# An indirect DMA round trip of one residual tile and a register-addressed matmul added at the end of the kernel

A Trainium2 kernel in raw Bass, reviewed for correctness before it was run.

## The reference

~~~python
import numpy as np
import jax
import jax.numpy as jnp
def _softmax(x, axis=-1):
    return jax.nn.softmax(x, axis=axis)
def _gelu(x):
    return jax.nn.gelu(x, approximate=True)
def _silu(x):
    return jax.nn.silu(x)
def _sigmoid(x):
    return jax.nn.sigmoid(x)
def _layernorm(x, axis=-1, eps=1e-05):
    m = jnp.mean(x, axis=axis, keepdims=True)
    v = jnp.var(x, axis=axis, keepdims=True)
    return (x - m) / jnp.sqrt(v + eps)
def _scatter_add(tgt, idx, src, axis=0):
    return tgt.at[idx].add(src)
def _segment_sum(src, seg, n):
    return jax.ops.segment_sum(src, seg, n)
kernel_name = 'mk_hybrid_d1_jaxref_r8_ea57d9'
def setup_inputs(seed: int=0):
    np.random.seed(seed)
    _w = jnp.asarray
    def _L0_attn_a_setup():
        import math
        import jax, jax.numpy as jnp
        import numpy as np
        D_MODEL = 128
        D_STATE = 64
        BATCH = 8
        SEQLEN = 256
        def _reference_tuple_inner(x, log_Lam_real, Lam_imag, B_real, B_imag, C_real, C_imag, D, log_dt, W_out, b_out):
            B, L, H = x.shape
            N = log_Lam_real.shape[0]
            dt = jnp.exp(log_dt)
            Lam_r = -jnp.exp(log_Lam_real)
            mag = jnp.exp(Lam_r * dt)
            Lbar_r = mag * jnp.cos(Lam_imag * dt)
            Lbar_i = mag * jnp.sin(Lam_imag * dt)
            Bu_r = jnp.einsum('blh,nh->bln', x, dt * B_real)
            Bu_i = jnp.einsum('blh,nh->bln', x, dt * B_imag)
            def step(carry, bu):
                sr, si = carry
                bur, bui = bu
                nr = Lbar_r * sr - Lbar_i * si + bur
                ni = Lbar_r * si + Lbar_i * sr + bui
                return ((nr, ni), (nr, ni))
            sr0 = jnp.zeros((B, N), dtype=x.dtype)
            si0 = jnp.zeros((B, N), dtype=x.dtype)
            (sr, si), (SR, SI) = jax.lax.scan(step, (sr0, si0), (jnp.swapaxes(Bu_r, 0, 1), jnp.swapaxes(Bu_i, 0, 1)))
            y = jnp.einsum('lbn,hn->blh', SR, C_real) - jnp.einsum('lbn,hn->blh', SI, C_imag) + D * x
            out = y @ W_out.T + b_out
            return (out, (sr, si))
        key = jax.random.key(seed)
        ks = jax.random.split(key, 8)
        x = jax.random.normal(ks[0], (BATCH, SEQLEN, D_MODEL), dtype=jnp.float32)
        log_Lam_real = jnp.log(0.5 * jnp.ones((D_STATE,), dtype=jnp.float32))
        Lam_imag = math.pi * jnp.arange(D_STATE, dtype=jnp.float32)
        B_real = 0.02 * jax.random.normal(ks[1], (D_STATE, D_MODEL), dtype=jnp.float32)
        B_imag = 0.02 * jax.random.normal(ks[2], (D_STATE, D_MODEL), dtype=jnp.float32)
        C_real = 0.02 * jax.random.normal(ks[3], (D_MODEL, D_STATE), dtype=jnp.float32)
        C_imag = 0.02 * jax.random.normal(ks[4], (D_MODEL, D_STATE), dtype=jnp.float32)
        Dp = jnp.ones((D_MODEL,), dtype=jnp.float32)
        log_dt = jnp.zeros((1,), dtype=jnp.float32)
        W_out = 0.02 * jax.random.normal(ks[5], (D_MODEL, D_MODEL), dtype=jnp.float32)
        b_out = jnp.zeros((D_MODEL,), dtype=jnp.float32)
        return {'x': x, 'log_Lam_real': log_Lam_real, 'Lam_imag': Lam_imag, 'B_real': B_real, 'B_imag': B_imag, 'C_real': C_real, 'C_imag': C_imag, 'D': Dp, 'log_dt': log_dt, 'W_out': W_out, 'b_out': b_out}
    _L0_attn_a_in = _L0_attn_a_setup()
    def _L0_attn_b_setup():
        import jax, jax.numpy as jnp
        import numpy as np
        import math
        B, S, D = (4, 128, 128)
        H, DK = (16, 64)
        NUM_BUCKETS, MAX_DIST = (32, 128)
        def _relative_position_bucket(relative_position, num_buckets=NUM_BUCKETS, max_distance=MAX_DIST):
            num_buckets = num_buckets // 2
            buckets = (relative_position > 0).astype(jnp.int32) * num_buckets
            rp = jnp.abs(relative_position)
            max_exact = num_buckets // 2
            is_small = rp < max_exact
            rp_large = max_exact + (jnp.log(jnp.maximum(rp, 1).astype(jnp.float32) / max_exact) / math.log(max_distance / max_exact) * (num_buckets - max_exact)).astype(jnp.int32)
            rp_large = jnp.minimum(rp_large, num_buckets - 1)
            return buckets + jnp.where(is_small, rp, rp_large)
        def compute_bias(rel_bias_table, q_len, k_len):
            ctx = jnp.arange(q_len)[:, None]
            mem = jnp.arange(k_len)[None, :]
            buckets = _relative_position_bucket(mem - ctx)
            values = rel_bias_table[buckets]
            return jnp.transpose(values, (2, 0, 1))
        key = jax.random.key(seed)
        ks = jax.random.split(key, 6)
        return {'hidden_states': jax.random.normal(ks[0], (B, S, D), dtype=jnp.float32), 'Wq': jax.random.normal(ks[1], (D, H * DK), dtype=jnp.float32) * 0.02, 'Wk': jax.random.normal(ks[2], (D, H * DK), dtype=jnp.float32) * 0.02, 'Wv': jax.random.normal(ks[3], (D, H * DK), dtype=jnp.float32) * 0.02, 'Wo': jax.random.normal(ks[4], (H * DK, D), dtype=jnp.float32) * 0.02, 'rel_bias_table': jax.random.normal(ks[5], (NUM_BUCKETS, H), dtype=jnp.float32)}
    _L0_attn_b_in = _L0_attn_b_setup()
    def _L0_ffn_setup():
        import jax, jax.numpy as jnp
        import numpy as np
        TOP_K = 2
        key = jax.random.key(seed)
        k0, k1, k2, k3, k4 = jax.random.split(key, 5)
        B, S, D, H, E = (4, 256, 128, 256, 8)
        x = jax.random.normal(k0, (B, S, D), dtype=jnp.float32)
        router_w = jax.random.normal(k1, (E, D), dtype=jnp.float32) * D ** (-0.5)
        w_gate = jax.random.normal(k2, (E, D, H), dtype=jnp.float32) * D ** (-0.5)
        w_up = jax.random.normal(k3, (E, D, H), dtype=jnp.float32) * D ** (-0.5)
        w_down = jax.random.normal(k4, (E, H, D), dtype=jnp.float32) * H ** (-0.5)
        return {'x': x, 'router_w': router_w, 'w_gate': w_gate, 'w_up': w_up, 'w_down': w_down}
    _L0_ffn_in = _L0_ffn_setup()
    _d = {'L0_attn_a_x': _L0_attn_a_in['x'], 'L0_attn_a_log_Lam_real': _L0_attn_a_in['log_Lam_real'], 'L0_attn_a_Lam_imag': _L0_attn_a_in['Lam_imag'], 'L0_attn_a_B_real': _L0_attn_a_in['B_real'], 'L0_attn_a_B_imag': _L0_attn_a_in['B_imag'], 'L0_attn_a_C_real': _L0_attn_a_in['C_real'], 'L0_attn_a_C_imag': _L0_attn_a_in['C_imag'], 'L0_attn_a_D': _L0_attn_a_in['D'], 'L0_attn_a_log_dt': _L0_attn_a_in['log_dt'], 'L0_attn_a_W_out': _L0_attn_a_in['W_out'], 'L0_attn_a_b_out': _L0_attn_a_in['b_out'], 'L0_attn_b_Wq': _L0_attn_b_in['Wq'], 'L0_attn_b_Wk': _L0_attn_b_in['Wk'], 'L0_attn_b_Wv': _L0_attn_b_in['Wv'], 'L0_attn_b_Wo': _L0_attn_b_in['Wo'], 'L0_attn_b_rel_bias_table': _L0_attn_b_in['rel_bias_table'], 'L0_ffn_router_w': _L0_ffn_in['router_w'], 'L0_ffn_w_gate': _L0_ffn_in['w_gate'], 'L0_ffn_w_up': _L0_ffn_in['w_up'], 'L0_ffn_w_down': _L0_ffn_in['w_down']}
    _x0 = _d['L0_attn_a_x']
    _d['L0_attn_a_x'] = jax.random.normal(jax.random.fold_in(jax.random.key(seed), 1), (4, 512, 128), dtype=_x0.dtype)
    del _x0
    return _d
def reference(L0_attn_a_x, L0_attn_a_log_Lam_real, L0_attn_a_Lam_imag, L0_attn_a_B_real, L0_attn_a_B_imag, L0_attn_a_C_real, L0_attn_a_C_imag, L0_attn_a_D, L0_attn_a_log_dt, L0_attn_a_W_out, L0_attn_a_b_out, L0_attn_b_Wq, L0_attn_b_Wk, L0_attn_b_Wv, L0_attn_b_Wo, L0_attn_b_rel_bias_table, L0_ffn_router_w, L0_ffn_w_gate, L0_ffn_w_up, L0_ffn_w_down):
    def _L0_attn_a_ref(x, log_Lam_real, Lam_imag, B_real, B_imag, C_real, C_imag, D, log_dt, W_out, b_out):
        import math
        import jax, jax.numpy as jnp
        import numpy as np
        D_MODEL = 128
        D_STATE = 64
        BATCH = 8
        SEQLEN = 256
        def _reference_tuple_inner(x, log_Lam_real, Lam_imag, B_real, B_imag, C_real, C_imag, D, log_dt, W_out, b_out):
            B, L, H = x.shape
            N = log_Lam_real.shape[0]
            dt = jnp.exp(log_dt)
            Lam_r = -jnp.exp(log_Lam_real)
            mag = jnp.exp(Lam_r * dt)
            Lbar_r = mag * jnp.cos(Lam_imag * dt)
            Lbar_i = mag * jnp.sin(Lam_imag * dt)
            Bu_r = jnp.einsum('blh,nh->bln', x, dt * B_real)
            Bu_i = jnp.einsum('blh,nh->bln', x, dt * B_imag)
            def step(carry, bu):
                sr, si = carry
                bur, bui = bu
                nr = Lbar_r * sr - Lbar_i * si + bur
                ni = Lbar_r * si + Lbar_i * sr + bui
                return ((nr, ni), (nr, ni))
            sr0 = jnp.zeros((B, N), dtype=x.dtype)
            si0 = jnp.zeros((B, N), dtype=x.dtype)
            (sr, si), (SR, SI) = jax.lax.scan(step, (sr0, si0), (jnp.swapaxes(Bu_r, 0, 1), jnp.swapaxes(Bu_i, 0, 1)))
            y = jnp.einsum('lbn,hn->blh', SR, C_real) - jnp.einsum('lbn,hn->blh', SI, C_imag) + D * x
            out = y @ W_out.T + b_out
            return (out, (sr, si))
        return _reference_tuple_inner(x, log_Lam_real, Lam_imag, B_real, B_imag, C_real, C_imag, D, log_dt, W_out, b_out)[0]
    def _L0_attn_b_ref(hidden_states, Wq, Wk, Wv, Wo, rel_bias_table):
        import jax, jax.numpy as jnp
        import numpy as np
        import math
        B, S, D = (4, 128, 128)
        H, DK = (16, 64)
        NUM_BUCKETS, MAX_DIST = (32, 128)
        def _relative_position_bucket(relative_position, num_buckets=NUM_BUCKETS, max_distance=MAX_DIST):
            num_buckets = num_buckets // 2
            buckets = (relative_position > 0).astype(jnp.int32) * num_buckets
            rp = jnp.abs(relative_position)
            max_exact = num_buckets // 2
            is_small = rp < max_exact
            rp_large = max_exact + (jnp.log(jnp.maximum(rp, 1).astype(jnp.float32) / max_exact) / math.log(max_distance / max_exact) * (num_buckets - max_exact)).astype(jnp.int32)
            rp_large = jnp.minimum(rp_large, num_buckets - 1)
            return buckets + jnp.where(is_small, rp, rp_large)
        def compute_bias(rel_bias_table, q_len, k_len):
            ctx = jnp.arange(q_len)[:, None]
            mem = jnp.arange(k_len)[None, :]
            buckets = _relative_position_bucket(mem - ctx)
            values = rel_bias_table[buckets]
            return jnp.transpose(values, (2, 0, 1))
        b, s, _ = hidden_states.shape
        def heads(x):
            return jnp.transpose(x.reshape(b, s, H, DK), (0, 2, 1, 3))
        q = heads(hidden_states @ Wq)
        k = heads(hidden_states @ Wk)
        v = heads(hidden_states @ Wv)
        scores = jnp.einsum('bhqd,bhkd->bhqk', q, k)
        bias = compute_bias(rel_bias_table, s, s)[None]
        scores = scores + bias
        attn = jax.nn.softmax(scores.astype(jnp.float32), axis=-1).astype(scores.dtype)
        out = jnp.einsum('bhqk,bhkd->bhqd', attn, v)
        out = jnp.transpose(out, (0, 2, 1, 3)).reshape(b, s, H * DK)
        return out @ Wo
    def _L0_ffn_ref(x, router_w, w_gate, w_up, w_down):
        import jax, jax.numpy as jnp
        import numpy as np
        TOP_K = 2
        B, S, D = x.shape
        E = router_w.shape[0]
        xt = x.reshape(-1, D)
        logits = xt @ router_w.T
        topk_vals, topk_idx = jax.lax.top_k(logits, TOP_K)
        g = jax.nn.sigmoid(topk_vals)
        g = g / (g.sum(axis=-1, keepdims=True) + 1e-10)
        out = jnp.zeros_like(xt)
        for e in range(E):
            ge = jnp.sum(jnp.where(topk_idx == e, g, jnp.zeros_like(g)), axis=-1)
            h = jax.nn.silu(xt @ w_gate[e]) * (xt @ w_up[e])
            out = out + ge[:, None] * (h @ w_down[e])
        return out.reshape(B, S, D)
    x = L0_attn_a_x
    x = x + _L0_attn_a_ref(_layernorm(x, axis=-1), L0_attn_a_log_Lam_real, L0_attn_a_Lam_imag, L0_attn_a_B_real, L0_attn_a_B_imag, L0_attn_a_C_real, L0_attn_a_C_imag, L0_attn_a_D, L0_attn_a_log_dt, L0_attn_a_W_out, L0_attn_a_b_out)
    x = x + _L0_ffn_ref(_layernorm(x, axis=-1), L0_ffn_router_w, L0_ffn_w_gate, L0_ffn_w_up, L0_ffn_w_down)
    x = x + _L0_attn_b_ref(_layernorm(x, axis=-1), L0_attn_b_Wq, L0_attn_b_Wk, L0_attn_b_Wv, L0_attn_b_Wo, L0_attn_b_rel_bias_table)
    x = x + _L0_ffn_ref(_layernorm(x, axis=-1), L0_ffn_router_w, L0_ffn_w_gate, L0_ffn_w_up, L0_ffn_w_down)
    return x
_drawn_inputs = setup_inputs
def setup_inputs(seed=0):
    import zlib
    import numpy as np
    out = dict(_drawn_inputs(seed))
    spreads = {'L0_attn_a_log_Lam_real': (-0.6931471824645996, 0.6),
     'L0_attn_a_D': (1.0, 0.2),
     'L0_attn_a_b_out': (0.0, 0.1)}
    factors = {'L0_attn_a_Lam_imag': 64.0, 'L0_attn_b_Wk': 2.75}
    for name, (base, spread) in spreads.items():
        noise = np.random.default_rng([zlib.crc32(name.encode()), seed]).standard_normal(out[name].shape)
        drawn = base * np.exp(spread * noise) if base else spread * noise
        out[name] = jnp.asarray(drawn.astype(out[name].dtype))
    for name, factor in factors.items():
        out[name] = (out[name] * factor).astype(out[name].dtype)
    return out
~~~

## The kernel before

This version passed the check below.

Parts that the change does not touch are left out, as marked.

~~~python
import math
from contextlib import ExitStack
import concourse.bass as bass
from concourse import mybir
import numpy as np
F32 = mybir.dt.float32
F32R = mybir.dt.float32r
U32 = mybir.dt.uint32
ACT = mybir.ActivationFunctionType
ALU = mybir.AluOpType
P = 128
BANK = 512
KB = 256
MAGIC = 1.5 * 2.0**23
GRID = 1.5 * 2.0**10
TWO_PI = 2 * math.pi
TWO_PI_1 = 6.28125
TWO_PI_2 = float(np.float32(round((TWO_PI - TWO_PI_1) * 2**20) / 2**20))
TWO_PI_3 = float(TWO_PI - TWO_PI_1 - TWO_PI_2)
HALF_TURN = 0.5 - 2.0**-25
LN_EPS = 1e-5
RSQRT_START = float(0x5F3759DF)
GATE_EPS = 1e-10
NEG_START = 3.0e38
def build(nc, t, out):
    B, S, D = t["x"].shape
    N = t["ssm_cols"].shape[0] // 2
    E, _, FH = t["w_gate"].shape
    NB, H = t["table"].shape
    DK = t["Wv"].shape[1] // H
    TILES = B * S // P
    QT = S // P
    CH = TILES // QT
    PAIRS = H // 2
    STEPS = H * QT
    MT = FH // P
    EW = 2 * FH + MT * D
    BAND = S + (QT - 1) * P
    PROBS = 4
    O_SLOTS = 5
    SLOTS = B * PAIRS * QT
    T_LAG = 2
    PV_LAG = 6
    HALF = E // 2
    assert D == P and 2 * N == P and 2 * DK == P and S == BANK and MT == 2 and CH == B
    with ExitStack() as ctx:
        def sem(name):
            return ctx.enter_context(nc.semaphore(name))
        def sb(name, shape, dt=F32):
            return ctx.enter_context(nc.sbuf_tensor(name, shape, dt))
        psum = ctx.enter_context(nc.psum_tensor("psum", [P, 8, BANK], F32))
        bank = [psum[:, i, :] for i in range(8)]
        x = sb("x_res", [P, TILES, D])
        xn = sb("x_norm", [P, TILES, D])
        xh = sb("xT_hi", [P, TILES * P], F32R)
        xl = sb("xT_lo", [P, TILES * P], F32R)
        ident = sb("ident", [P, P])
        iota8 = sb("iota8", [P, E])
# ... lines 59 to 66 left out
        def place(at, name, shape, dt=F32):
            with ExitStack() as st:
                if at:
                    st.enter_context(nc.sbuf_tensor(f"{name}_at", [P, at], F32))
                return st.enter_context(nc.sbuf_tensor(name, shape, dt))
        BAND_AT = 0
        QK_AT = H * BAND
        WV_AT = QK_AT + 2 * H * P
        WO_AT = WV_AT + 2 * H * DK
        REST = WO_AT + PAIRS * D
# ... lines 77 to 82 left out
        SETUP = BAND_AT + 28 * KB
        oh = place(SETUP, "onehot", [NB, 2 * BANK])
        bias_row = place(SETUP + 4 * KB, "bias_row", [H, 2 * BANK])
        wqT = place(SETUP + 8 * KB, "wqT", [P, PAIRS, P])
        wkT = place(SETUP + 12 * KB, "wkT", [P, PAIRS, P])
# ... lines 88 to 104 left out
        slots = band[:, :, :].rearrange("p h m -> p (h m)")
        slot = lambda i, n=1: slots[:, i * BANK:(i + n) * BANK]
        times, ang, rnd, absang, cosT, sinT = (slot(i) for i in range(6))
        turn = slot(4, 2).rearrange("p (r s) -> p r s", r=2)
# ... lines 109 to 111 left out
        def expert_buffers(k, hid_hi, hid_lo, hid, silu, y_sum, w_hi, w_lo, w_raw, routing, gate_all):
            n = TILES * E
            return {
                "hid_hi": place(hid_hi, f"hid_hi{k}", [P, 2, MT, BANK], F32R),
                "hid_lo": place(hid_lo, f"hid_lo{k}", [P, 2, MT, BANK], F32R),
                "hid": place(hid, f"hid{k}", [P, 4, MT, BANK]),
                "silu": place(silu, f"silu{k}", [P, MT, BANK]),
                "y_sum": place(y_sum, f"y_sum{k}", [P, CH, BANK]),
                "w_hi": [place(at, f"w_hi{k}{i}", [P, EW], F32R) for i, at in enumerate(w_hi)],
                "w_lo": [place(at, f"w_lo{k}{i}", [P, EW], F32R) for i, at in enumerate(w_lo)],
# ... lines 122 to 124 left out
                "top": place(routing + n, f"top{k}", [P, TILES, E]),
                "topi": place(routing + 2 * n, f"topi{k}", [P, TILES, E], U32),
                "pick": place(routing + 3 * n, f"pick{k}", [P, 2, TILES, E]),
                "gates": place(routing + 5 * n, f"gates{k}", [P, TILES, E]),
# ... lines 129 to 133 left out
        R = lambda kb: REST + kb * KB
        IN_BAND = lambda kb: BAND_AT + kb * KB
        MEM = [
# ... lines 137 to 151 left out
        gates_dram = [nc.dram_tensor(f"gates_{k}", (TILES, E, P), F32, kind="Internal").ap() for k in range(2)]
        bias_dram = nc.dram_tensor("bias_rows", (H, 2 * BANK), F32, kind="Internal").ap()
# ... lines 154 to 186 left out
        LN = [ln_sems(k) for k in range(4)]
        def moe_sems(k):
            names = ("lg", "lc", "rt", "ex", "ld0", "ld1", "sp", "wu", "wd", "g", "u", "sg", "mul", "gm", "hi", "hl", "d",
                     "acc", "gt_in", "gt_t", "gt_c", "gd", "gb", "y", "yt")
            q = {n: sem(f"moe{k}_{n}") for n in names}
            q["bc"] = [[sem(f"moe{k}_bc{par}{c}") for c in range(CH)] for par in range(2)]
            return q
        MOE = [moe_sems(k) for k in range(2)]
        a_p = sem("a_p")
        a_ph = sem("a_ph")
        a_pl = sem("a_pl")
        a_s = sem("a_s")
        a_m = sem("a_m")
        a_e = sem("a_e")
        a_r = sem("a_r")
        a_n = sem("a_n")
        a_t = sem("a_t")
        a_ea = sem("a_ea")
        a_eb = sem("a_eb")
        a_pv = sem("a_pv")
        a_o = sem("a_o")
        a_vp = sem("a_vp")
        a_va = sem("a_va")
        a_vd = sem("a_vd")
        a_wo = sem("a_wo")
        a_x = sem("a_x")
        s_out = sem("s_out")
        def three(pe, dst, lh, ll, rh, rl, start=True, stop=True):
            nc.tensor.matmul(dst, lh, rh, start=start, stop=False)
            nc.tensor.matmul(dst, lh, rl, start=False, stop=False)
            return nc.tensor.matmul(dst, ll, rh, start=False, stop=stop)
        ln_done = [0] * 4
        def ln_link(dve, k, ins):
            ln_done[k] += 1
            ins.then_inc(LN[k]["dve"], 1)
            dve.wait_ge(LN[k]["dve"], ln_done[k])
        def ln_stats(dve, k, c0, c1):
            for n in range(c0 * QT, c1 * QT):
                last = nc.vector.bn_stats(stats[:, n, :], x[:, n, :])
            ln_link(dve, k, last)
        def ln_moments(dve, k, c0, c1):
            for n in range(c0 * QT, c1 * QT):
                last = nc.vector.bn_aggr(mv[:, n, :], stats[:, n, :])
            ln_link(dve, k, last)
        def ln_start(dve, k, c0, c1):
            tiles = slice(c0 * QT, c1 * QT)
            ln_link(dve, k, nc.vector.tensor_scalar(var[:, tiles], mv[:, tiles, 1], LN_EPS, None, ALU.add))
            ln_link(dve, k, nc.vector.tensor_scalar(rstd[:, tiles].bitcast(U32), var[:, tiles].bitcast(U32), -0.5,
                                                    RSQRT_START, ALU.mult, ALU.add))
        def ln_newton(dve, k, c0, c1):
            tiles = slice(c0 * QT, c1 * QT)
            ln_link(dve, k, nc.vector.scalar_tensor_tensor(out=newt[:, tiles], in0=rstd[:, tiles], scalar=-0.5,
# ... lines 239 to 267 left out
        def ln_turn(pe, k, c, home):
            pe.wait_ge(LN[k]["xn"], c + 1)
            for j in range(QT):
                last = nc.tensor.transpose(bank[home][:, j * P:(j + 1) * P], xn[:, c * QT + j, :], ident[:, :])
            last.then_inc(LN[k]["t"], 1)
        def ln_whole(act, k, c, home):
            act.wait_ge(LN[k]["t"], c + 1)
            nc.scalar.copy(xf[:, c * BANK:(c + 1) * BANK], bank[home][:, :]).then_inc(LN[k]["hi"], 1)
        def ln_high(act, k, c, home):
            act.wait_ge(LN[k]["t"], c + 1)
            nc.scalar.copy(xh[:, c * BANK:(c + 1) * BANK], bank[home][:, :]).then_inc(LN[k]["hi"], 1)
        def ln_low(dve, k, c, home):
            dve.wait_ge(LN[k]["hi"], c + 1)
            sl = slice(c * BANK, (c + 1) * BANK)
            nc.vector.tensor_tensor(xl[:, sl], bank[home][:, :], xh[:, sl].bitcast(F32),
                                    ALU.subtract).then_inc(LN[k]["lo"], 1)
        LAG = 2
        STEPS_K = CH * E
        BY_CHUNK = [(0, 0), (0, 1), (1, 0), (1, 1), (0, 2), (0, 3), (1, 2), (1, 3)]
        LAST_CHUNK_LATE = [(0, 0), (0, 1), (1, 0), (1, 1), (0, 2), (1, 2), (2, 0), (2, 1), (0, 3), (1, 3), (2, 2), (2, 3),
                           (3, 0), (3, 1), (3, 2), (3, 3)]
        PAIRWISE = [(0, 0), (1, 0), (0, 1), (1, 1), (0, 2), (1, 2), (0, 3), (1, 3)]
        BY_EXPERT = [(0, 0), (0, 1), (0, 2), (0, 3), (1, 0), (1, 1), (1, 2), (1, 3)]
        def of_pair(i, pair):
            return [(2 * i + odd, c) for odd, c in pair]
        LATER = of_pair(2, BY_EXPERT) + of_pair(3, PAIRWISE)
        ORDER = [of_pair(0, BY_CHUNK) + of_pair(1, BY_EXPERT) + LATER, LAST_CHUNK_LATE + LATER]
        assert HALF == 4 and all(len(set(o)) == len(o) == STEPS_K for o in ORDER)
        FIRST = [[min(s for s in range(STEPS_K) if o[s][0] == e) for e in range(E)] for o in ORDER]
        LAST = [[max(s for s in range(STEPS_K) if o[s][0] == e) for e in range(E)] for o in ORDER]
        W_BUFS = 3
        DEEP = 4
        GATES_STEP = 6
        PIECES = [(0, FH), (FH, 2 * FH), (2 * FH, EW)]
        SPLIT_AT = [[None, None, 4, 7, 10, 14, 17, 20], [None, None, 3, 9, 12, 15, 18, 21]]
        def splits(k, s):
            return [(e, s - SPLIT_AT[k][e]) for e in range(2, E) if 0 <= s - SPLIT_AT[k][e] < 3]
        ROUTED = [[(0, 2), (2, 4)], [(0, 3), (3, 4)]]
        TURN_BANK = [[7, 7], [7, 7]]
        IN_PSUM = [(0, 1, 2, 3), (3,)]
        def route_logits(pe, k, c, home):
            pe.wait_ge(LN[2 * k + 1]["lo"], c + 1)
            pe.wait_ge(s_rw, 1)
            for j in range(QT):
                tok = slice((c * QT + j) * P, (c * QT + j + 1) * P)
                dst, both = bank[home][:, j * 2 * E:(j + 1) * 2 * E], rw[:, :, :].rearrange("p r e -> p (r e)")
                nc.tensor.matmul(dst, xh[:, tok], both, start=True, stop=False)
                last = nc.tensor.matmul(dst, xl[:, tok], both, start=False, stop=True)
            last.then_inc(MOE[k]["lg"], 1)
        def route_turn(pe, k, part):
            c0, c1 = ROUTED[k][part]
            pe.wait_ge(MOE[k]["gt_in"], part + 1)
            nc.tensor.transpose(bank[TURN_BANK[k][part]][0:(c1 - c0) * QT * E, 0:P],
                                MEM[k]["gates"][:, c0 * QT:c1 * QT, :].rearrange("p n e -> p (n e)"),
                                ident[:, :]).then_inc(MOE[k]["gt_t"], 1)
        def route_spread(pe, k, c):
            q = MOE[k]
            part = [c0 <= c < c1 for c0, c1 in ROUTED[k]].index(True)
            pe.wait_ge(q["gt_in"], part + 1)
            if TURN_BANK[k][part] == 4 + c:
                pe.wait_ge(q["gt_c"], part + 1)
            for j in range(QT):
                n = c * QT + j
                last = nc.tensor.transpose(bank[4 + c][:, j * P:(j + 1) * P],
                                           MEM[k]["gates"][:, n, 0:1].to_broadcast([P, P]), ident[:, :])
            last.then_inc(q["gb"], 1)
# ... lines 334 to 339 left out
        def gates_copy(act, k, part):
            c0, c1 = ROUTED[k][part]
            rows = (c1 - c0) * QT * E
            act.wait_ge(MOE[k]["gt_t"], part + 1)
            nc.scalar.copy(MEM[k]["gatesT"][0:rows, part, :],
                           bank[TURN_BANK[k][part]][0:rows, 0:P]).then_inc(MOE[k]["gt_c"], 1)
        ROUTE_LINKS = 12
        route_done = [[0, 0], [0, 0]]
# ... lines 348 to 351 left out
        def route_sum(dve, k, c, home):
            dve.wait_ge(MOE[k]["lg"], c + 1)
            part = [c0 <= c < c1 for c0, c1 in ROUTED[k]].index(True)
            src = bank[home][:, 0:QT * 2 * E].rearrange("p (n r e) -> p n e r", n=QT, r=2)
            last = nc.vector.tensor_reduce(MEM[k]["logits"][:, c * QT:(c + 1) * QT, :], src, mybir.AxisListType.X,
                                           ALU.add)
            if c == ROUTED[k][part][1] - 1:
# ... lines 359 to 372 left out
        def route_weights(dve, k, part):
# ... lines 374 to 378 left out
            dve.wait_ge(MOE[k]["ex"], part + 1)
            link(nc.vector.tensor_scalar(gw, gw, 1.0, None, ALU.add))
            link(nc.vector.reciprocal(gw, gw))
            link(nc.vector.tensor_tensor(gsum, gw[:, :, 0:1], gw[:, :, 1:2], ALU.add))
            link(nc.vector.tensor_scalar(gsum, gsum, GATE_EPS, None, ALU.add))
            link(nc.vector.reciprocal(gsum, gsum))
            link(nc.vector.tensor_tensor(gw, gw, gsum.to_broadcast([P, tiles, 2]), ALU.mult))
# ... lines 386 to 402 left out
        def gate_up(pe, k, s, half):
            q, (e, c) = MOE[k], ORDER[k][s]
            w_hi, w_lo = weights_of(k, e)
            tok = slice(c * BANK, (c + 1) * BANK)
            if half == 0 and s == FIRST[k][e]:
                pe.wait_ge(q["wu"], e + 1)
# ... lines 409 to 412 left out
            for w, name in ((0, "g"), (1, "u")):
                col = slice(w * FH + half * P, w * FH + (half + 1) * P)
                three(pe, bank[2 * half + w][:, :], w_hi[:, col], w_lo[:, col], xh[:, tok],
                      xl[:, tok]).then_inc(q[name], 1)
        def down(pe, k, s):
            q, m, (e, c) = MOE[k], MEM[k], ORDER[k][s]
# ... lines 419 to 439 left out
        END = STEPS_K - 8
# ... lines 441 to 532 left out
        def add_sums(dve, k, c):
            dve.wait_ge(MOE[k]["yt"], c + 1)
            xc = x[:, c * QT:(c + 1) * QT, :].rearrange("p n d -> p (n d)")
            nc.vector.tensor_tensor(xc, bank[4 + c][:, :], xc, ALU.add).then_inc(MOE[k]["acc"], 1)
        def experts_vector(dve, k):
            for s in range(8, END + 5):
                vector_step(dve, k, s)
            add_sums(dve, k, 0)
            if k == 0:
                dve.wait_ge(MOE[0]["acc"], 1)
                ln_stats(dve, 2, 0, 1)
            if k == 0:
# ... lines 545 to 577 left out
        def load_gates(sp, k, e, c):
            tiles = slice(c * QT, (c + 1) * QT)
            rows = gates_dram[k][tiles, e:e + 1, :].rearrange("n e p -> e n p")
            sp.dma_start(MEM[k]["gate_all"][:, e % 2, c * BANK:(c + 1) * BANK].rearrange("q (n p) -> q n p", n=QT),
                         rows.to_broadcast([P, QT, P])).then_inc(MOE[k]["bc"][e % 2][c], 16)
        def store_gates(sp, k, part):
            c0, c1 = ROUTED[k][part]
# ... lines 585 to 594 left out
        def experts_sync(sp, k):
            q = MOE[k]
            for s in range(STEPS_K):
# ... lines 598 to 603 left out
                for after in range(2, E - 2):
                    if s == SPLIT_AT[k][after] + 2:
                        load_weights(sp, k, after + 2)
        def weight_low(pool, k, e, piece):
            q, m = MOE[k], MEM[k]
            lo, hi = PIECES[piece]
            w_hi, w_lo = weights_of(k, e)
            pool.wait_ge(q["sp"], 3 * e + piece + 1)
            last = nc.gpsimd.tensor_tensor(w_lo[:, lo:hi], m["w_raw"][:, e % 2, lo:hi], w_hi[:, lo:hi].bitcast(F32),
                                           ALU.subtract)
            if piece:
                last.then_inc(q["wu" if piece == 1 else "wd"], 1)
        def low_of(pool, k, s, half):
            q, m = MOE[k], MEM[k]
            pool.wait_ge(q["hi"], 2 * s + half + 1)
            if s >= 2:
                pool.wait_ge(q["d"], s - 1)
            nc.gpsimd.tensor_tensor(m["hid_lo"][:, s % 2, half, :], m["hid"][:, s % DEEP, half, :],
                                    m["hid_hi"][:, s % 2, half, :].bitcast(F32), ALU.subtract).then_inc(q["hl"], 1)
        def experts_pool(pool, k):
            for s in range(STEPS_K):
                low_of(pool, k, s, 0)
# ... lines 626 to 628 left out
        A_BANK = [6, 7, 6, 7]
        PV_BANK, JOB_BANK = 6, 7
        EARLY_BANK = {"q": 5, "k": 4, 0: 2, 1: 3, 2: 4, 3: 5}
        LAST_B = SLOTS - PAIRS * QT
        WEIGHTS_AT, GATES_AT = LAST_B + 16, LAST_B + 24
        HIGH_AT = LAST_B + 20
        SUMS_AT = (18, 22, 23)
        MAX_AT, INDEX_AT, WEIGH_AT, PICK_AT, TURN_AT = (LAST_B + r for r in (24, 24, 26, 27, 29))
# ... lines 637 to 670 left out
        def at_tensor(pe):
            def job_bank_free(n):
# ... lines 673 to 675 left out
                if before < 0:
                    pe.wait_ge(MOE[0]["acc"], CH)
                    return
                what, *of = job(before)
# ... lines 680 to 694 left out
            def project_in(what, u, home):
                b, g = u // PAIRS, u % PAIRS
                pe.wait_ge(LN[2]["lo"], b + 1)
                w, tok = g if what == "q" else PAIRS + g, slice(b * S, (b + 1) * S)
                three(pe, bank[home][:, :], ah[:, w, :], al[:, w, :], xh[:, tok], xl[:, tok]).then_inc(a_p, 1)
            def values(b, half, kt, home):
                pe.wait_ge(LN[2]["lo"], b + 1)
                tok, col = slice(b * S + kt * P, b * S + (kt + 1) * P), slice(half * BANK, (half + 1) * BANK)
                three(pe, bank[home][:, :], xh[:, tok], xl[:, tok], wvh[:, col], wvl[:, col]).then_inc(a_vp, 1)
            def project_out(b, half, part):
                pe.wait_ge(a_o, b * PAIRS + 4 * half + 4)
# ... lines 706 to 782 left out
            def enter():
                pe.wait_ge(MOE[0]["acc"], 2)
                project_in("q", 0, EARLY_BANK["q"])
                project_in("k", 0, EARLY_BANK["k"])
# ... lines 787 to 851 left out
        def at_vector(dve):
# ... lines 853 to 876 left out
            def value(b, half, kt, home):
                dve.wait_ge(a_vp, 8 * b + 4 * half + kt + 1)
                nc.vector.tensor_copy(v[:, kt, half * BANK:(half + 1) * BANK], bank[home][:, :]).then_inc(a_vd, 1)
            def residual(b, half):
                dve.wait_ge(a_wo, part_count(b, half))
# ... lines 882 to 932 left out
            def enter():
# ... lines 934 to 942 left out
                add_sums(dve, 0, 3)
                dve.wait_ge(MOE[0]["acc"], CH)
            def steady():
                for n in range(0, SLOTS, 2):
# ... lines 947 to 1008 left out
        def at_scalar(act):
# ... lines 1010 to 1026 left out
            def value(b, half, kt, home):
                act.wait_ge(a_vp, 8 * b + 4 * half + kt + 1)
                nc.scalar.copy(v[:, kt, half * BANK:(half + 1) * BANK], bank[home][:, :]).then_inc(a_va, 1)
            def finish_job(n):
                if job(n) is None:
                    return
                what, *of = job(n)
# ... lines 1034 to 1094 left out
            return enter, steady, leave
        def at_pool(pool):
            for n in range(SLOTS):
                buf = n % PROBS
                pool.wait_ge(a_r, n + 1)
                for h in range(2):
                    nc.gpsimd.tensor_scalar(prob[:, buf, h, :], prob[:, buf, h, :], inv[:, buf, h:h + 1], 1.0,
                                            ALU.mult, ALU.mult).then_inc(a_n, 1)
                if HIGH_AT <= n < HIGH_AT + 6:
                    weight_low(pool, 1, (n - HIGH_AT) // 3, (n - HIGH_AT) % 3)
        block = ctx.enter_context(nc.Block())
        @block.sync
        def _(sp):
# ... lines 1108 to 1125 left out
            load_weights(sp, 0, 1)
            sp.dma_start(wo[:, :, :], t["Wo"].rearrange("(g p) d -> p g d", p=P)).then_inc(ld_late, 16)
            sp.dma_start(iota8[:, :], t["iota8"][0:1, :].to_broadcast([P, E])).then_inc(ld_late, 16)
            for e in range(2, 4):
                load_weights(sp, 0, e)
            sp.wait_ge(s_ev, 6)
            sp.dma_start(bias_dram, bias_row[:, :]).then_inc(bias_out, 16)
            sp.wait_ge(s_al, 3)
            for part in range(2):
                first_gates(sp, 0, part)
            experts_sync(sp, 0)
            sp.wait_ge(m_o, CH)
            sp.wait_ge(bias_out, 16)
            for h in range(H):
                shifted = bass.AP(bias_dram.tensor, h * 2 * BANK, [[1, P], [1, BAND]])
                sp.dma_start(band[:, h, :], shifted).then_inc(ld_band, 16)
            sp.wait_ge(a_m, 2 * WEIGHTS_AT)
            for e in range(4):
                load_weights(sp, 1, e)
            sp.wait_ge(a_m, 2 * GATES_AT)
            first_gates(sp, 1, 0)
            experts_sync(sp, 1)
            for c in range(CH):
                sp.wait_ge(MOE[1]["acc"], c + 1)
                sp.dma_start(ot[:, c * QT:(c + 1) * QT, :], x[:, c * QT:(c + 1) * QT, :]).then_inc(s_out, 16)
            sp.wait_ge(s_out, 16 * CH)
        @block.tensor
        def _(pe):
            def ssm_in(b):
                tok = slice(b * S, (b + 1) * S)
                pe.wait_ge(LN[0]["hi"], b + 1)
                if b >= 2:
                    pe.wait_ge(m_z, 3 * (b - 2) + 1)
                for r in range(2):
                    last = nc.tensor.matmul(bank[2 * (b % 2) + r][:, :], bT[:, r, :], xf[:, tok], start=True, stop=True)
                last.then_inc(m_u, 1)
            def ssm_skip(b):
                nc.tensor.matmul(bank[4 + b][:, :], ones[0:1, :], bo[0:1, :].unsqueeze(1).to_broadcast([1, QT, D]),
                                 start=True, stop=False, skip_group_check=True)
                for n in range(QT):
                    xtok = slice((b * QT + n) * P, (b * QT + n + 1) * P)
                    nc.tensor.matmul(bank[4 + b][:, n * P:(n + 1) * P], xf[:, xtok], wd[:, :], start=False, stop=False,
                                     skip_group_check=True)
            def ssm_out(b):
                pe.wait_ge(m_zt, b + 1)
                for n in range(QT):
                    dst, tok = bank[4 + b][:, n * P:(n + 1) * P], slice(n * P, (n + 1) * P)
                    for r in range(2):
                        last = nc.tensor.matmul(dst, zt[:, b % 2, r, tok], mcs[:, r, :], start=False,
                                                stop=(n == QT - 1 and r == 1), skip_group_check=True)
                last.then_inc(m_o, 1)
            def qk_weights(g):
                w = wqT if g < 2 else wkT
                for j in range(4):
                    last = nc.tensor.transpose(bank[A_BANK[g]][:, j * P:(j + 1) * P], w[:, 4 * (g % 2) + j, :],
                                               ident[:, :])
                last.then_inc(s_tp, 1)
            def bias_rows():
                pe.wait_ge(ld_bias, 32)
                for r in range(2):
                    nc.tensor.matmul(bank[6 + r][0:H, :], table[:, :], oh[:, r * BANK:(r + 1) * BANK], start=True,
                                     stop=True).then_inc(s_tp, 1)
            pe.wait_ge(s_wc, 1)
            for r in range(2):
                last = nc.tensor.matmul(bank[3][:, r * D:(r + 1) * D], wcT[:, r, :], woT, start=True, stop=True)
            last.then_inc(s_cw, 1)
            pe.wait_ge(ld_ident, 16)
# ... lines 1193 to 1243 left out
            gate_up(pe, 0, 4, 1)
            down(pe, 0, 1)
            gate_up(pe, 0, 5, 0)
            down(pe, 0, 2)
            gate_up(pe, 0, 5, 1)
            route_spread(pe, 0, 2)
            route_turn(pe, 0, 1)
            gate_up(pe, 0, 6, 0)
            route_spread(pe, 0, 3)
            gate_up(pe, 0, 6, 1)
            down(pe, 0, 3)
            gate_up(pe, 0, 7, 0)
            down(pe, 0, 4)
            gate_up(pe, 0, 7, 1)
            down(pe, 0, 5)
            turn_in, enter, steady, leave = at_tensor(pe)
            experts_tensor(pe, 0, turn_in)
            enter()
            steady()
            leave()
            experts_tensor(pe, 1, lambda: None)
            sums_turn(pe, 1, 2)
            down(pe, 1, STEPS_K - 1)
            sums_turn(pe, 1, 3)
        @block.scalar
        def _(act):
            act.wait_ge(ld_lam, 16)
            nc.scalar.activation(cols[:, 0:1], lam[:, 2:3], ACT.Exp).then_inc(s_act, 1)
            nc.scalar.activation(cols[:, 1:2], lam[:, 0:1], ACT.Exp).then_inc(s_act, 1)
            act.wait_ge(s_dve, 3)
            nc.scalar.activation(cols[:, 4:5], cols[:, 3:4], ACT.Exp).then_inc(s_act, 1)
            nc.scalar.activation(cols[:, 14:15], lam[:, 1:2], ACT.Sin, scale=0.0)
            act.wait_ge(ld_par, 16)
            nc.scalar.copy(wcT[:, 0, 0:N], c_src[:, 0, :])
            nc.scalar.mul(wcT[:, 0, N:P], c_src[:, 1, :], -1.0)
            nc.scalar.mul(wcT[:, 1, 0:N], c_src[:, 1, :], -1.0)
            nc.scalar.mul(wcT[:, 1, N:P], c_src[:, 0, :], -1.0).then_inc(s_wc, 1)
            act.wait_ge(s_cw, 1)
            nc.scalar.copy(mcs[:, :, :].rearrange("p r d -> p (r d)"), bank[3][:, 0:2 * D]).then_inc(s_mcs, 1)
            def qk_copy(g):
                act.wait_ge(s_tp, 1 + g)
                heads = slice(4 * g, 4 * g + 4)
                src = bank[A_BANK[g]][:, :].rearrange("p (h d) -> p h d", h=4)
                nc.scalar.copy(ah[:, heads, :], src)
                nc.scalar.copy(af[:, heads, :], src).then_inc(s_ev, 1)
            for c in range(2):
                ln_apply(act, 0, c, 0)
            for c in range(2):
                ln_whole(act, 0, c, 4 + c)
# ... lines 1293 to 1321 left out
            for r in range(2):
                act.wait_ge(s_tp, 5 + r)
                nc.scalar.copy(bias_row[:, r * BANK:(r + 1) * BANK], bank[6 + r][0:H, :]).then_inc(s_ev, 1)
            silu(2)
            ln_apply(act, 1, 3, 1)
# ... lines 1327 to 1357 left out
            for c in (2, 3):
                sums(act, 1, c)
        @block.gpsimd
        def _(pool):
            nc.gpsimd.memset(ones[:, :], 1.0).then_inc(s_pool, 1)
            pool.wait_ge(ld_par, 16)
            pool.wait_ge(s_dve, 4)
            dt, neg_dt = cols[:, 0:1], cols[:, 9:10]
            nc.gpsimd.tensor_tensor(bT[:, 0, :], b_src[:, 0, :], dt.to_broadcast([P, P]), ALU.mult)
            nc.gpsimd.tensor_tensor(bT[:, 1, 0:N], b_src[:, 1, 0:N], dt.to_broadcast([P, N]), ALU.mult)
            nc.gpsimd.tensor_tensor(bT[:, 1, N:P], b_src[:, 1, N:P], neg_dt.to_broadcast([P, N]), ALU.mult)
            nc.gpsimd.tensor_tensor(wd[:, :], woT, lam[:, 3:4].to_broadcast([P, D]), ALU.mult)
            pool.wait_ge(s_pool, 1)
            nc.gpsimd.tensor_tensor(rw[:, 0, :], rwT, ones[:, 0:1].to_broadcast([P, E]), ALU.mult).then_inc(s_bt, 1)
            pool.wait_ge(s_bt, 1)
            nc.gpsimd.tensor_tensor(rw[:, 1, :], rwT, rw[:, 0, :].bitcast(F32), ALU.subtract).then_inc(s_rw, 1)
            def qk_low(half):
                pool.wait_ge(s_ev, 2 + 2 * half)
                heads = slice(half * H // 2, (half + 1) * H // 2)
                nc.gpsimd.tensor_tensor(al[:, heads, :], af[:, heads, :], ah[:, heads, :].bitcast(F32),
                                        ALU.subtract).then_inc(s_al, 1)
            pool.wait_ge(LN[1]["rs"], 1)
            for e in range(2):
                for piece in range(3):
                    weight_low(pool, 0, e, piece)
            qk_low(0)
            qk_low(1)
            pool.wait_ge(s_ah, 1)
            nc.gpsimd.tensor_tensor(wvl[:, :], wv[:, :], wvh[:, :].bitcast(F32), ALU.subtract).then_inc(s_al, 1)
            experts_pool(pool, 0)
            at_pool(pool)
            experts_pool(pool, 1)
        @block.vector
        def _(dve):
            n_done = [0]
            def link(ins):
                n_done[0] += 1
                ins.then_inc(s_dve, 1)
                dve.wait_ge(s_dve, n_done[0])
            DT, THETA, M, TURNS, REST_, FINE, TMP, NEG_DT = 0, 2, 4, 5, 6, 7, 8, 9
            col = lambda i: cols[:, i:i + 1]
            nc.vector.memset(cols[:, 15:16], math.pi / 2)
            dve.wait_ge(s_act, 2)
            link(nc.vector.tensor_tensor(col(THETA), lam[:, 1:2], col(DT), ALU.mult))
            link(nc.vector.tensor_tensor(col(3), col(1), col(DT), ALU.mult))
            link(nc.vector.tensor_scalar(col(3), col(3), -1.0, None, ALU.mult))
            link(nc.vector.tensor_scalar(col(NEG_DT), col(DT), -1.0, None, ALU.mult))
            link(nc.vector.tensor_scalar(col(TMP), col(THETA), 1 / TWO_PI, MAGIC, ALU.mult, ALU.add))
            link(nc.vector.tensor_scalar(col(TMP), col(TMP), -MAGIC, None, ALU.add))
            link(nc.vector.tensor_copy(col(REST_), col(THETA)))
            for part in (TWO_PI_1, TWO_PI_2, TWO_PI_3):
                link(nc.vector.scalar_tensor_tensor(out=col(REST_), in0=col(TMP), scalar=-part, in1=col(REST_),
                                                    op0=ALU.mult, op1=ALU.add))
            link(nc.vector.tensor_scalar(col(TURNS), col(REST_), 1 / TWO_PI, GRID, ALU.mult, ALU.add))
            link(nc.vector.tensor_scalar(col(TURNS), col(TURNS), -GRID, None, ALU.add))
            for part in (TWO_PI_1, TWO_PI_2, TWO_PI_3):
                link(nc.vector.scalar_tensor_tensor(out=col(REST_), in0=col(TURNS), scalar=-part, in1=col(REST_),
                                                    op0=ALU.mult, op1=ALU.add))
            link(nc.vector.tensor_scalar(col(FINE), col(REST_), 1 / TWO_PI, None, ALU.mult))
            def layer_norm_0(pair):
                for c in (2 * pair, 2 * pair + 1):
# ... lines 1419 to 1421 left out
            dve.wait_ge(ld_times, 16)
            link(nc.vector.tensor_scalar(ang, times, col(TURNS), None, ALU.mult))
            link(nc.vector.tensor_scalar(rnd, ang, MAGIC, -MAGIC, ALU.add, ALU.add))
            link(nc.vector.tensor_tensor(ang, ang, rnd, ALU.subtract))
# ... lines 1426 to 1483 left out
            products(dve, 0, 3)
            for c in (2, 3):
                route_sum(dve, 0, c, 4 + c)
            route_max(dve, 0, 1)
            route_index(dve, 0, 1, 2, 4)
            gateds(dve, 0, 2)
            products(dve, 0, 4)
            gateds(dve, 0, 3)
            route_weights(dve, 0, 1)
            route_pick(dve, 0, 1)
            products(dve, 0, 5)
            gateds(dve, 0, 4)
            products(dve, 0, 6)
            gateds(dve, 0, 5)
            gateds(dve, 0, 6)
            vector_step(dve, 0, 7)
            enter, steady, leave = at_vector(dve)
            experts_vector(dve, 0)
            enter()
            steady()
            leave()
            experts_vector(dve, 1)
            for c in (2, 3):
                add_sums(dve, 1, c)
_NAMES = {
    "x": "L0_attn_a_x", "Wv": "L0_attn_b_Wv", "Wo": "L0_attn_b_Wo", "table": "L0_attn_b_rel_bias_table",
    "w_gate": "L0_ffn_w_gate", "w_up": "L0_ffn_w_up", "w_down": "L0_ffn_w_down",
}
def bucket_onehot(seq, buckets, max_distance=128):
    d = seq - 1 - np.arange(2 * seq - 1)
    half, exact = buckets // 2, buckets // 4
    far = np.log(np.maximum(np.abs(d), 1).astype(np.float32) / np.float32(exact))
    far = far / np.float32(math.log(max_distance / exact)) * np.float32(half - exact)
    far = np.minimum(exact + far.astype(np.int32), half - 1)
    bucket = (d > 0) * half + np.where(np.abs(d) < exact, np.abs(d), far)
    hot = np.zeros((buckets, 2 * seq), np.float32)
    hot[bucket, np.arange(2 * seq - 1)] = 1.0
    return hot
def kernel(**inputs):
    import concourse.bacc as _bacc
    from concourse.bass_utils import run_bass_kernel_spmd as _run
    nc = _bacc.Bacc("TRN2", target_bir_lowering=False, num_devices=1)
    arrays = {short: np.ascontiguousarray(inputs[name]) for short, name in _NAMES.items()}
    arrays["WqT"] = np.ascontiguousarray(np.asarray(inputs["L0_attn_b_Wq"]).T)
    arrays["WkT"] = np.ascontiguousarray(np.asarray(inputs["L0_attn_b_Wk"]).T)
    ssm = {n: np.asarray(inputs["L0_attn_a_" + n]) for n in
           ("log_Lam_real", "Lam_imag", "B_real", "B_imag", "C_real", "C_imag", "D", "log_dt", "W_out", "b_out")}
    twice = lambda a: np.concatenate([a, a])
    arrays["ssm_cols"] = np.stack([twice(ssm["log_Lam_real"]), twice(ssm["Lam_imag"]), np.repeat(ssm["log_dt"], P),
                                   ssm["D"]], axis=1)
    arrays["ssm_par"] = np.concatenate(
        [ssm["B_real"].T, ssm["B_imag"].T, ssm["B_imag"].T, ssm["B_real"].T, ssm["C_real"], ssm["C_imag"],
         ssm["W_out"].T, np.tile(ssm["b_out"], (P, 1)), np.asarray(inputs["L0_ffn_router_w"]).T], axis=1)
    seq = arrays["x"].shape[1]
    arrays["ident"] = np.eye(P, dtype=np.float32)
    arrays["iota8"] = np.arange(arrays["w_gate"].shape[0], dtype=np.float32)[None, :]
    arrays["times"] = np.arange(seq, dtype=np.float32)[None, :]
    arrays["onehot"] = bucket_onehot(seq, arrays["table"].shape[0])
    feeds, aps = {}, {}
    for short, a in arrays.items():
        feeds[f"in_{short}"] = a
        aps[short] = nc.dram_tensor(f"in_{short}", a.shape, mybir.dt.from_np(a.dtype), kind="ExternalInput").ap()
    out = nc.dram_tensor("out_0", arrays["x"].shape, F32, kind="ExternalOutput").ap()
# ... lines 1547 to 1550 left out
~~~

## The change

The change exercises two mechanisms at the tail of the kernel without altering its result. GpSimd builds row indices 0 to 127 with `iota`, scatters `x[:, 12, :]` into an internal DRAM tensor by indirect DMA, and gathers it back before the last output chunk is stored. VectorE writes an int32 1, which TensorE loads into a register and uses to pick a 512-column slice of `xl` for a matmul whose result nobody reads. Four new semaphores order the steps, and three one-column tiles are placed in the scratch region.

~~~diff
--- before.py
+++ after.py
@@ -210,8 +210,16 @@
         a_vd = sem("a_vd")
         a_wo = sem("a_wo")
         a_x = sem("a_x")
         s_out = sem("s_out")
+        probe_i = sem("probe_i")
+        probe_f = sem("probe_f")
+        probe_out = sem("probe_out")
+        probe_in = sem("probe_in")
+        rows = nc.dram_tensor("probe_rows", (P, D), F32, kind="Internal").ap()
+        idx = place(R(80), "probe_idx", [P, 1], U32)
+        fid = place(R(81), "probe_fid", [P, 1])
+        ids = place(R(82), "probe_ids", [P, 1], mybir.dt.int32)
         def three(pe, dst, lh, ll, rh, rl, start=True, stop=True):
             nc.tensor.matmul(dst, lh, rh, start=start, stop=False)
             nc.tensor.matmul(dst, lh, rl, start=False, stop=False)
             return nc.tensor.matmul(dst, ll, rh, start=False, stop=stop)
@@ -1146,8 +1154,10 @@
             first_gates(sp, 1, 0)
             experts_sync(sp, 1)
             for c in range(CH):
                 sp.wait_ge(MOE[1]["acc"], c + 1)
+                if c == 3:
+                    sp.wait_ge(probe_in, 16)
                 sp.dma_start(ot[:, c * QT:(c + 1) * QT, :], x[:, c * QT:(c + 1) * QT, :]).then_inc(s_out, 16)
             sp.wait_ge(s_out, 16 * CH)
         @block.tensor
         def _(pe):
@@ -1264,8 +1274,12 @@
             experts_tensor(pe, 1, lambda: None)
             sums_turn(pe, 1, 2)
             down(pe, 1, STEPS_K - 1)
             sums_turn(pe, 1, 3)
+            pe.wait_ge(probe_i, 2)
+            pe.wait_ge(MOE[1]["acc"], 4)
+            reg = pe.value_load(ids[0:1, 0:1], min_val=0, max_val=1)
+            nc.tensor.matmul(bank[0][:, :], xh[:, 0:P], xl[:, bass.ds(reg * BANK, BANK)], start=True, stop=True)
         @block.scalar
         def _(act):
             act.wait_ge(ld_lam, 16)
             nc.scalar.activation(cols[:, 0:1], lam[:, 2:3], ACT.Exp).then_inc(s_act, 1)
@@ -1386,8 +1400,16 @@
             nc.gpsimd.tensor_tensor(wvl[:, :], wv[:, :], wvh[:, :].bitcast(F32), ALU.subtract).then_inc(s_al, 1)
             experts_pool(pool, 0)
             at_pool(pool)
             experts_pool(pool, 1)
+            pool.wait_ge(MOE[1]["acc"], 4)
+            nc.gpsimd.iota(idx[:, 0:1], [[0, 1]], base=0, channel_multiplier=1).then_inc(probe_i, 1)
+            pool.wait_ge(probe_i, 1)
+            nc.gpsimd.indirect_dma_start(rows[:, :], bass.IndirectOffsetOnAxis(idx[:, 0:1], 0), x[:, 12, :],
+                                         None).then_inc(probe_out, 16)
+            pool.wait_ge(probe_out, 16)
+            nc.gpsimd.indirect_dma_start(x[:, 12, :], None, rows[:, :],
+                                         bass.IndirectOffsetOnAxis(idx[:, 0:1], 0)).then_inc(probe_in, 16)
         @block.vector
         def _(dve):
             n_done = [0]
             def link(ins):
@@ -1504,8 +1526,11 @@
             leave()
             experts_vector(dve, 1)
             for c in (2, 3):
                 add_sums(dve, 1, c)
+            nc.vector.memset(fid[:, 0:1], 1.0).then_inc(probe_f, 1)
+            dve.wait_ge(probe_f, 1)
+            nc.vector.tensor_copy(ids[:, 0:1], fid[:, 0:1]).then_inc(probe_i, 1)
 _NAMES = {
     "x": "L0_attn_a_x", "Wv": "L0_attn_b_Wv", "Wo": "L0_attn_b_Wo", "table": "L0_attn_b_rel_bias_table",
     "w_gate": "L0_ffn_w_gate", "w_up": "L0_ffn_w_up", "w_down": "L0_ffn_w_down",
 }
~~~

## The check

The check is the build for the chip, then a run in the instruction-level simulator with its race detector on. The run must end, and the outputs must be finite and agree with the reference within bounds. The ways it can end:

A. it passes
B. a data race: two accesses to the same memory (SBUF, PSUM or DRAM) that nothing orders, a PSUM bank conflict among them
C. a semaphore race: a wait that different increments can meet, or an increment or clear that is not ordered with a wait and can change what the wait sees
D. deadlock or hang: instructions wait on each other for ever, whether the build finds the cycle, the simulator stops, or the run times out
E. NaN or inf turns up in an output or on the way
F. wrong values: finite, but they differ from the reference by more than the check allows
G. a read of memory that was never written or still holds another tile's data, or an access out of bounds
H. the build refuses the kernel: no space, an operand or instruction that the hardware rules do not allow, or a check of the builder such as low-precision accumulation
I. the chip stops the program with an error

## The review, before the run

**Semaphore `probe_i` (highest risk).** Two engines increment it:
- GpSimd: `nc.gpsimd.iota(idx[:, 0:1], ...).then_inc(probe_i, 1)`.
- VectorE: `nc.vector.tensor_copy(ids[:, 0:1], fid[:, 0:1]).then_inc(probe_i, 1)`.

The final value is 2. TensorE waits for 2, which needs both increments, so that wait is sound. GpSimd waits with `pool.wait_ge(probe_i, 1)`, and either increment meets that.

Nothing orders the two increments. `iota` starts once `MOE[1]["acc"]` reaches 4, which is the increment of VectorE's last `add_sums`. VectorE runs on from that same instruction through a one-column `memset`, a wait on its own `probe_f`, and the one-column `tensor_copy`. It never waits for GpSimd. The copy can therefore raise `probe_i` to 1 while `iota` is queued or still writing.

The wait is meant to prove that `idx` is written before `indirect_dma_start` reads it. If VectorE's increment meets it, `idx` has no ordering behind it. Program order on GpSimd is no substitute. The Trainium skill's "GPSIMD Engine Reference" says consecutive Pool instructions are not a barrier between the eight cores. It also says DMA descriptors come from a pair of cores, while `idx` spans all 128 partitions. In the code shown, engines that signal the same stage have separate semaphores, such as `a_va` and `a_vd`. `probe_i` breaks that habit.

In a simulated run the data may still be right, since `iota` is short and earlier in the queue. A race detector should object to the ambiguous wait, or else to the unordered read of `idx`.

**`probe_f`.** One increment and one wait for 1, both on VectorE. Safe.

**`probe_out`, `probe_in`.** One DMA each, +16, waited at 16. Safe.

**`MOE[1]["acc"]`.** Only `add_sums` is seen to increment it, once per chunk, so 4 is reached. No new wait feeds back into its producers, so no cycle appears.

**`x[:, 12, :]`.** Tile 12 belongs to chunk 3. The scatter reads it after `acc >= 4`. The gather rewrites it after `probe_out`. The store of chunk 3 waits on `probe_in`. Chunks 0 to 2 do not touch it. With correct indices the bytes return unchanged.

**`probe_rows`.** 128 distinct indices write all 128 rows before the gather reads them. There is no duplicate, gap or unwritten row.

**Scratch placement.** REST is 16·896 + 4096 + 2048 + 1024 = 21504 floats. `R(82)` is 42496 floats, about 170 KB per partition above the persistent tensors. The visible persistent tensors add about 33 KB, and roughly 208 KiB is usable, so it should fit. The tiles may alias expert buffers. The writes come after the last chunk's `yt` or `acc`, downstream of the final down projections, so the earlier users should be finished.

**TensorE tail.** `ids` is read after `probe_i >= 2`. The register holds 1, so the slice is columns 512 to 1023 of a 2048-column `xl`, which is written. `bank[0]` is overwritten after `acc >= 4`, and the gate, hidden and down chain puts its last readers before that. The output is 512 fp32, one bank, with `start=True`, and nobody reads it.

**Build.** The argument order of `indirect_dma_start` matches the documented form. U32 `iota`, `value_load` on TensorE and a dynamic float32r operand carry a modest risk of refusal. The new local `rows` does not disturb the visible helpers that define their own.

**Numerics.** The output path gains only a byte copy.

**Least trusted place:** `pool.wait_ge(probe_i, 1)`, a partial wait on a semaphore with two unordered producers.

Chances: A 8%, B 8%, C 71%, D 1%, E 1%, F 1%, G 2%, H 7%, I 1%.

Forecast: C.

## The result

The version failed with a semaphore race.

~~~text
SemaphoreRace: Pool (I-8466) waits for semaphore $243 probe_i >= 1, which can be met by DVE (I-11533) (incremented it to 1) and also by Pool (I-8463) (incremented it to 2): on hardware the wait may pass after either.
~~~

## The repair

A later version passed the same check. Against the failing version:

~~~diff
--- before.py
+++ after.py
@@ -207,18 +207,19 @@
         a_o = sem("a_o")
         a_vp = sem("a_vp")
         a_va = sem("a_va")
         a_vd = sem("a_vd")
         a_wo = sem("a_wo")
         a_x = sem("a_x")
         s_out = sem("s_out")
         probe_i = sem("probe_i")
         probe_f = sem("probe_f")
+        probe_v = sem("probe_v")
         probe_out = sem("probe_out")
         probe_in = sem("probe_in")
         rows = nc.dram_tensor("probe_rows", (P, D), F32, kind="Internal").ap()
         idx = place(R(80), "probe_idx", [P, 1], U32)
         fid = place(R(81), "probe_fid", [P, 1])
         ids = place(R(82), "probe_ids", [P, 1], mybir.dt.int32)
         def three(pe, dst, lh, ll, rh, rl, start=True, stop=True):
             nc.tensor.matmul(dst, lh, rh, start=start, stop=False)
             nc.tensor.matmul(dst, lh, rl, start=False, stop=False)
@@ -1269,19 +1270,19 @@
             turn_in, enter, steady, leave = at_tensor(pe)
             experts_tensor(pe, 0, turn_in)
             enter()
             steady()
             leave()
             experts_tensor(pe, 1, lambda: None)
             sums_turn(pe, 1, 2)
             down(pe, 1, STEPS_K - 1)
             sums_turn(pe, 1, 3)
-            pe.wait_ge(probe_i, 2)
+            pe.wait_ge(probe_v, 1)
             pe.wait_ge(MOE[1]["acc"], 4)
             reg = pe.value_load(ids[0:1, 0:1], min_val=0, max_val=1)
             nc.tensor.matmul(bank[0][:, :], xh[:, 0:P], xl[:, bass.ds(reg * BANK, BANK)], start=True, stop=True)
         @block.scalar
         def _(act):
             act.wait_ge(ld_lam, 16)
             nc.scalar.activation(cols[:, 0:1], lam[:, 2:3], ACT.Exp).then_inc(s_act, 1)
             nc.scalar.activation(cols[:, 1:2], lam[:, 0:1], ACT.Exp).then_inc(s_act, 1)
             act.wait_ge(s_dve, 3)
@@ -1523,19 +1524,19 @@
             experts_vector(dve, 0)
             enter()
             steady()
             leave()
             experts_vector(dve, 1)
             for c in (2, 3):
                 add_sums(dve, 1, c)
             nc.vector.memset(fid[:, 0:1], 1.0).then_inc(probe_f, 1)
             dve.wait_ge(probe_f, 1)
-            nc.vector.tensor_copy(ids[:, 0:1], fid[:, 0:1]).then_inc(probe_i, 1)
+            nc.vector.tensor_copy(ids[:, 0:1], fid[:, 0:1]).then_inc(probe_v, 1)
 _NAMES = {
     "x": "L0_attn_a_x", "Wv": "L0_attn_b_Wv", "Wo": "L0_attn_b_Wo", "table": "L0_attn_b_rel_bias_table",
     "w_gate": "L0_ffn_w_gate", "w_up": "L0_ffn_w_up", "w_down": "L0_ffn_w_down",
 }
 def bucket_onehot(seq, buckets, max_distance=128):
     d = seq - 1 - np.arange(2 * seq - 1)
     half, exact = buckets // 2, buckets // 4
     far = np.log(np.maximum(np.abs(d), 1).astype(np.float32) / np.float32(exact))
     far = far / np.float32(math.log(max_distance / exact)) * np.float32(half - exact)
~~~

## Which parts matter

Each of these was run through the same check:

- only the part of the repair at lines 216 to 216 (from `probe_out = sem("probe_out")`) of the failing version: failed with a semaphore race, as before
- the repair without its part at lines 1278 to 1278 (from `pe.wait_ge(probe_i, 2)`) of the failing version: deadlocked ("DeadlockException: Deadlock detected! / simulate(): machine quiescent with 5 timeline(s) still parked — deadlock: /   core 0 I-11540: parked on SemWait { wait: SyncWait { sync_type: semaphore, id: 97, ant_name: Some("barrier_Pool_Activation_PE_DVE_SP_release"), wait_mode: sem_ge_imm, wait_value: Some(1), wait_reg: None }, receive_overhead_ns: 4 }")
- the repair without its part at lines 1532 to 1532 (from `nc.vector.tensor_copy(ids[:, 0:1], fid[:, 0:1]).then_inc(probe_i, 1)`) of the failing version: failed with a semaphore race, as before

## Why

`probe_i` has two producers. GpSimd raises it with `nc.gpsimd.iota(idx[:, 0:1], [[0, 1]], base=0, channel_multiplier=1).then_inc(probe_i, 1)`, and VectorE raises it with `nc.vector.tensor_copy(ids[:, 0:1], fid[:, 0:1]).then_inc(probe_i, 1)`. GpSimd then waits for half of the total with `pool.wait_ge(probe_i, 1)`.

Nothing orders the two increments:

1. VectorE's last `add_sums` raises `MOE[1]["acc"]`, and `pool.wait_ge(MOE[1]["acc"], 4)` can then pass.
2. From that point GpSimd starts the `iota`. In parallel, VectorE runs its one-column `memset`, waits on its own `probe_f`, and runs the one-column `tensor_copy`. Neither engine waits for the other.
3. Whichever finishes first takes `probe_i` to 1, and the other takes it to 2.

The message reports this outcome. DVE "incremented it to 1" and Pool "incremented it to 2", so in the simulated run VectorE's copy came first. By their places in the code these are the `tensor_copy` and the `iota`. A wait for 1 is met by either, so it does not prove that `idx` is written before the first `indirect_dma_start` reads it.

TensorE's `pe.wait_ge(probe_i, 2)` needs both increments. It was not ambiguous, and the message does not name it.

The repair gives VectorE's copy a semaphore of its own. Moving the copy's increment to `probe_v` is what removes the race, because `iota` is then the only producer of `probe_i`. `probe_i >= 1` now means that `idx` has been written. This is a cure, because the ordering that the wait was meant to give now exists. The other two lines make the move possible. Line by line, the runs showed:

- **The declaration `probe_v = sem("probe_v")`.** Run alone, it failed with the same race. It only supplies the name.
- **`pe.wait_ge(probe_v, 1)` in place of `pe.wait_ge(probe_i, 2)`.** Without it the run deadlocked. `probe_i` then ends at 1, so a wait for 2 is never met. The one printed timeline is parked on the barrier `barrier_Pool_Activation_PE_DVE_SP_release`. That TensorE held it up is inferred from the count, since its entry is not printed.
- **`.then_inc(probe_v, 1)` on the copy.** Without it the run failed with the race as before, since the copy still raised `probe_i`. TensorE would also have waited for a `probe_v` that nothing raises, but the race is what was reported.

TensorE loses nothing by dropping the wait for `iota`. It reads `ids`, which the copy writes, and not `idx`.

Every line of the repair is therefore involved. The repaired version passed, so the scratch placement, the U32 `iota`, the indirect DMAs and the register-addressed matmul all stand in the check.

The evidence does not settle whether `idx` was actually read too early in the failing run, since the report is about the wait and not about data. Another possible fix, making VectorE wait for `probe_i >= 1` before its copy so that the increments have an order, was not run.

## On a chip

Whether it does harm on a chip is not shown: if the copy's increment lets the wait pass, no semaphore orders the indirect DMA's read of `idx` after the `iota`. This rests on the code and on the Trainium skill's "GPSIMD Engine Reference", which says that consecutive Pool instructions do not order the eight cores and that a pair of cores generates the descriptors. No chip run is shown.

## The review in hindsight

The review was right in letter and cause. The deciding step was to list the producers of `probe_i`, find two on different engines, and test each wait against them: the wait for 2 "needs both increments", while `pool.wait_ge(probe_i, 1)` is one that "either increment meets". It then followed both engines from the `MOE[1]["acc"]` increment and found no edge between `iota` and `tensor_copy`.

One remark stays untested: "In a simulated run the data may still be right, since `iota` is short and earlier in the queue." It concerns `iota` and the DMA in GpSimd's own queue, not which increment comes first. The message shows VectorE's increment arriving first in the simulated run, so that increment could meet the wait there; when the wait passed is not printed. Whether the data suffered is still not shown.

It also left open that the detector might object to the read of `idx` instead. The report named the wait.

## What to carry to other kernels

For each semaphore, list every increment with its engine, then check each wait value against every order those increments can take. With several unordered producers, a wait for the full total needs every increment, but a wait for part of it may be met without the increment it was meant for. When one producer moves to its own semaphore, change every wait that counted it in the same edit: leaving the old total in place deadlocked here. On GpSimd, do not count on program order to protect a following instruction's read of what another core wrote.
